# A change to a kernel

A Trainium2 kernel in raw Bass for eight cores. Each change is traced through the code before it is run; then its result is given, and at the end why.

## The inputs

From the reference program:

~~~python
kernel_name = 'mk_adj_resnorm_d1_adj_256_2a7fae'
_drawn_inputs = setup_inputs
def setup_inputs(seed: int = 0):
    np.random.seed(seed)
    _w = jnp.asarray
    def _rec_inputs():
        import jax
        import jax.numpy as jnp
        _gk = jax.random.key(seed)
        x = -0.0005207 + 1.001 * jax.random.normal(jax.random.fold_in(_gk, 1), (8, 2048, 256), jnp.float32)
        _w = (1.0 + jnp.arange(2048, dtype=jnp.float32)) ** -0.5
        _w = _w / _w.mean()
        _pij = jnp.clip(0.0078125 * _w[:, None] * _w[None, :], 0.0, 1.0)
        _a = jax.random.uniform(jax.random.fold_in(_gk, 2), (8, 2048, 2048)) < _pij
        adj = _a.astype(jnp.int32)
        return x, adj
    x, adj = _rec_inputs()
    def _L0_gnn_setup():
        import jax, jax.numpy as jnp
        import numpy as np
        B, N, D = (8, 1024, 256)
        H, HO = (4, 64)
        T = 5
        NEG = -1000000000.0
        EPS = 1e-06
        key = jax.random.key(seed)
        ks = jax.random.split(key, 6)
        nodes_embed = jax.random.normal(ks[0], (B, N, D), dtype=jnp.float32)
        node_adj = jax.random.randint(ks[1], (B, N, N), 0, T + 1)
        W = jax.random.normal(ks[2], (H, D, HO), dtype=jnp.float32) * (1.0 / np.sqrt(D))
        a_src = jax.random.normal(ks[3], (H, T, HO), dtype=jnp.float32) * 0.1
        a_dst = jax.random.normal(ks[4], (H, T, HO), dtype=jnp.float32) * 0.1
        bias = jnp.zeros((H, HO), dtype=jnp.float32)
        ln_gamma = jnp.ones((H, HO), dtype=jnp.float32)
        ln_beta = jnp.zeros((H, HO), dtype=jnp.float32)
        return {'nodes_embed': nodes_embed, 'node_adj': node_adj, 'W': W, 'a_src': a_src, 'a_dst': a_dst, 'bias': bias, 'ln_gamma': ln_gamma, 'ln_beta': ln_beta}
    _L0_gnn_all = _L0_gnn_setup()
    _L0_gnn_in = {k: v for k, v in _L0_gnn_all.items() if k in ('W', 'a_src', 'a_dst', 'bias', 'ln_gamma', 'ln_beta', )}
    del _L0_gnn_all
    return {
        "x": x,
        "adj": adj,
        "L0_gnn_W": _L0_gnn_in["W"],
        "L0_gnn_a_src": _L0_gnn_in["a_src"],
        "L0_gnn_a_dst": _L0_gnn_in["a_dst"],
        "L0_gnn_bias": _L0_gnn_in["bias"],
        "L0_gnn_ln_gamma": _L0_gnn_in["ln_gamma"],
        "L0_gnn_ln_beta": _L0_gnn_in["ln_beta"],
    }
def setup_inputs(seed=0):
    import zlib
    import numpy as np
    out = dict(_drawn_inputs(seed))
    spreads = {'L0_gnn_bias': (0.0, 0.1), 'L0_gnn_ln_gamma': (1.0, 0.2), 'L0_gnn_ln_beta': (0.0, 0.1)}
    factors = {}
    for name, (base, spread) in spreads.items():
        noise = np.random.default_rng([zlib.crc32(name.encode()), seed]).standard_normal(out[name].shape)
        drawn = base * np.exp(spread * noise) if base else spread * noise
        out[name] = jnp.asarray(drawn.astype(out[name].dtype))
    for name, factor in factors.items():
        out[name] = (out[name] * factor).astype(out[name].dtype)
    return out
~~~

## The kernel

This version passes the check below. Parts that the changes do not touch are left out, as marked.

~~~python
import numpy as np
from contextlib import ExitStack
import concourse.bass as bass
from concourse import mybir
F32 = mybir.dt.float32
F16 = mybir.dt.float16
BF16 = mybir.dt.bfloat16
F8 = mybir.dt.float8e4
U32 = mybir.dt.uint32
I32 = mybir.dt.int32
ALU = mybir.AluOpType
ACT = mybir.ActivationFunctionType
AX = mybir.AxisListType
CORES = 8
P = 128
EDGE4 = 0x38383838
NOT_EDGE4 = 0xC7C7C7C7
BIG = 2.0 ** 100
QUANTUM = 1.5 * 2.0 ** -40
SCALE = 4096.0
TINY = 2.0 ** -90
SLOPE = 0.01
EPS_HEAD = 1e-6
EPS_OUT = 1e-5
NEG = -1e9
SPAN_LIMIT = 11.0
LOW_LIMIT = 60.0
SIZE_LIMIT = 1e6
H_LIMIT = 15.9
HALVES = 2
WARM_BEATS = 80
ORDER = [(half, h) for half in range(2) for h in range(4)]
FEATURE_ORDER = list(range(8, 16)) + list(range(8))
OPERAND_ORDER = (0, 2, 1, 3)
MASK_SLOTS = 6
U_SLOTS = 4
SCORE_ROWS = 3
UNIT_STEPS = 28
OUT_STEPS = 4
FIRST_STORES = 16 * 4
class Steps:
    def __init__(self, sem):
        self.sem, self.base, self.n = sem, 0, 0
    def rebase(self, base):
        self.base, self.n = base, 0
    def chain(self, eng, ins):
        ins.then_inc(self.sem, 1)
        self.n += 1
        eng.wait_ge(self.sem, self.base + self.n)
def wait(eng, sem, value):
    if value > 0:
        eng.wait_ge(sem, value)
def adj_resnorm(nc, x, adj, x_cols, adj_cols, w, w_rows, w_cols, a_cols, a_src, a_dst, bias, gamma, beta, out):
    with nc.sbuf_tensor("flag", [1, 1], I32) as flag, nc.semaphore("y_out") as stored:
        fast_pass(nc, flag, stored, x, x_cols, adj_cols, w_rows, w_cols, a_cols, bias, gamma, beta, out)
        general_pass(nc, flag, stored, x, adj, w, a_src, a_dst, bias, gamma, beta, out)
def fast_pass(nc, flag, y_out, x, x_cols, adj_cols, w_rows, w_cols, a_cols, bias, gamma, beta, out):
    _, N, D = x.shape
    H, HO = gamma.shape
    KB = D // P
    TILES = N // P
    Q = TILES // 4
    HALF = N // HALVES
    HT = HALF // P
    UNITS = HALVES * H
    E1 = HO + 1
    SC = 2 * H
    WE = D + SC
    assert (N, D, H, HO) == (2048, 256, 4, 64) and TILES * SC == P
    TAIL = [(0, 4), (4, 4)]
    ctx = ExitStack()
    with ctx:
        def sb(name, shape, dt=F32):
            return ctx.enter_context(nc.sbuf_tensor(name, shape, dt))
        def sem(name):
            return ctx.enter_context(nc.semaphore(name))
# ... lines 77 to 83 left out
        xT = sb("xT", [P, Q, KB, 512])
        xr = xT[:].rearrange("p q k i -> p (q k i)").rearrange("p (t d) -> p t d", d=D)
# ... lines 86 to 100 left out
        betaB = sb("betaB", [P, D])
# ... lines 102 to 114 left out
        mv = sb("mv", [P, HT, 2])
        mvt = sb("mvt", [P, HT, 2])
        mvh = sb("mvh", [P, HT, 2])
        rs2 = sb("rs2", [P, HT])
        rst = sb("rst", [P, HT])
        rsh = sb("rsh", [P, HT])
        nmr = sb("nmr", [P, 2, HT])
        epsH = sb("epsH", [P, 1])
        epsO = sb("epsO", [P, 1])
# ... lines 124 to 130 left out
        acc = ctx.enter_context(nc.psum_tensor("acc", [P, 8, 512], F32))
        tiles = acc[:].rearrange("p b (t e) -> p (b t) e", t=2)
        SPREAD, MISC = 4, 6
        rows_d = nc.dram_tensor("score_rows", [P, P], F32).ap()
# ... lines 135 to 142 left out
        xr_in = [sem(f"xr_in{i}") for i in range(HALVES)]
# ... lines 144 to 173 left out
        used = sem("used")
# ... lines 175 to 177 left out
        ln1 = sem("ln1")
        res = sem("res")
        var2 = sem("var2")
        std2 = sem("std2")
        varh = sem("varh")
        stdh = sem("stdh")
        vart = sem("vart")
        stdt = sem("stdt")
        nm_done = sem("nm_done")
        y_done = sem("y_done")
        y_last = sem("y_last")
        v_step = sem("v_step")
        p_step = sem("p_step")
# ... lines 191 to 193 left out
        def words(t, i, w):
            return t[:, i:i + w].rearrange("p w i c -> p (w i c)").bitcast(U32)
        def edge_words(m, w=1):
            return words(Mt[:, m // Q], m % Q, w)
        def rows_of(t):
            return t[0].rearrange("(t p) d -> p t d", p=P)
        block = ctx.enter_context(nc.Block())
        @block.sync
        def _(sp):
            sp.dma_start(aa[:], a_cols.rearrange("i e g s -> (i e) g s")).then_inc(a_in, 16)
            for j in range(2):
                sp.dma_start(xT[:, j], x_cols[j]).then_inc(x_in[j], 16)
            sp.dma_start(We[:, :, 0:D], w_rows).then_inc(we_in, 16)
            for j in range(2, Q):
                sp.dma_start(xT[:, j], x_cols[j]).then_inc(x_in[j], 16)
            for dst, src in ((biasB, bias), (gammaB, gamma), (betaB, beta)):
                sp.dma_start(dst[:], src.rearrange("(o h) e -> o (h e)", o=1).to_broadcast([P, D])).then_inc(const_in, 16)
            sp.wait_ge(rows_set, 1)
            sp.dma_start(rows_d, rowsS[:]).then_inc(rows_out, 16)
            sp.wait_ge(rows_out, 16)
            flat = rows_d.rearrange("(h s t) p -> h s (t p)", h=H, s=2)
            def load_scores(n):
                half, h = ORDER[n]
                if n >= SCORE_ROWS:
                    sp.wait_ge(u_done, 4 * (n - SCORE_ROWS) + 4)
                src = flat[h, 0:1, half * HALF:(half + 1) * HALF]
                sp.dma_start(sB[:, n % SCORE_ROWS, :], src.to_broadcast([P, HALF])).then_inc(sB_in[n], 16)
            load_scores(2)
            load_scores(3)
            sp.wait_ge(h_full, TILES)
            sp.wait_ge(sB_full, 4)
            sp.wait_ge(x_summed, Q)
            for half in range(HALVES):
                sp.wait_ge(adj_in[2 * half + 5], 16)
                sp.dma_start(xr[:, half * HT:(half + 1) * HT, :], rows_of(x)[:, half * HT:(half + 1) * HT, :]
                             ).then_inc(xr_in[half], 16)
                load_scores(4 + half)
            for n in range(6, UNITS):
                load_scores(n)
            def store(ready, value, t0, nt):
                sp.wait_ge(ready, value)
                sp.dma_start(rows_of(out)[:, t0:t0 + nt, :], xr[:, t0:t0 + nt, :]).then_inc(y_out, 16)
            store(y_done, 1, 0, HT)
            store(y_done, 2, HT, 4)
            store(y_last, 1, HT + 4, 2)
            store(y_last, 2, HT + 6, 2)
        @block.gpsimd
        def _(pool):
            ps = Steps(p_step)
            G = nc.gpsimd
            def chain(ins):
                ps.chain(pool, ins)
            chain(G.memset(ident[:], 0.0))
            G.affine_select(out=ident[:], in_=ident[:], compare_op=ALU.not_equal, fill=1.0,
                            base=0, pattern=[[-1, P]], channel_multiplier=1).then_inc(made, 1)
            pool.wait_ge(made, 1)
            def load_edges(m):
                pool.dma_start(Mt[:, m // Q, m % Q], adj_cols[m]).then_inc(adj_in[m], 16)
            def operands(h, j, t0, nt):
                ts = slice(t0, t0 + nt)
                t = Tt[:, 0:nt]
                hi, lo = Xh[h][:, ts, 2 * E1 * j:2 * E1 * j + E1], Xh[h][:, ts, 2 * E1 * j + E1:2 * E1 * (j + 1)]
                factors = Bx[:, j, h, ts].unsqueeze(2).to_broadcast([P, nt, E1])
                chain(G.tensor_tensor(t, hx[:, ts, h, :], factors, ALU.mult))
                chain(G.tensor_scalar(hi, t, 1.0, 0.0, ALU.mult, ALU.add))
                return G.tensor_tensor(lo, t, hi, ALU.subtract)
            def residual_in(half):
                pool.wait_ge(xr_in[half], 16)
                for t in range(half * HT, (half + 1) * HT, 2):
                    v = xr[:, t:t + 2, :]
                    chain(G.tensor_tensor(v, v, betaB[:].unsqueeze(1).to_broadcast([P, 2, D]), ALU.add))
            def head_apply(n):
                half, h = ORDER[n]
                shape = [P, HT, HO]
                pool.wait_ge(ln1, n + 1)
                v = hx[:, half * HT:(half + 1) * HT, h, 0:HO]
                y = xr[:, half * HT:(half + 1) * HT, h * HO:(h + 1) * HO]
                chain(G.tensor_tensor(v, v, mv1[:, n, :, 0:1].to_broadcast(shape), ALU.subtract))
                chain(G.tensor_tensor(v, v, rs1[:, n].unsqueeze(2).to_broadcast(shape), ALU.mult))
                chain(G.tensor_tensor(v, v, gammaB[:, h * HO:(h + 1) * HO].unsqueeze(1).to_broadcast(shape), ALU.mult))
                G.tensor_tensor(y, y, v, ALU.add).then_inc(res, 1)
            pool.wait_ge(x_in[2], 16)
            for m in range(4):
                load_edges(m)
            pool.wait_ge(bx_done, 1)
            for i, q in enumerate(OPERAND_ORDER):
                pool.wait_ge(h_out, FEATURE_ORDER.index(4 * q + 3) + 1)
                chain(operands(0, 0, 4 * q, 4))
                operands(0, 1, 4 * q, 4).then_inc(x_prep0, 1)
                pool.wait_ge(x_prep0, i + 1)
            for h in range(1, H):
                for g in range(2):
                    if h < 3:
                        load_edges(2 + 2 * h + g)
                    chain(operands(h, 0, 8 * g, 8))
                    operands(h, 1, 8 * g, 8).then_inc(x_prep, 1)
                    pool.wait_ge(x_prep, 2 * (h - 1) + g + 1)
            pool.wait_ge(const_in, 16 * 3)
            residual_in(0)
            for n in range(4):
                head_apply(n)
            residual_in(1)
            for n in range(4, UNITS - 1):
                head_apply(n)
        @block.scalar
        def _(act):
            act.dma_start(wc[:], w_cols).then_inc(w_in, 16)
            def sum_features(j):
                act.wait_ge(x_in[j], 16)
                junk = Gm[:, j].rearrange("p i c -> p (i c)").bitcast(F32).rearrange("p (k i) -> p k i", k=KB)
                for kb in range(KB):
                    last = nc.scalar.activation(junk[:, kb], xT[:, j, kb, :], ACT.Copy,
                                                accum_out=xpart[:, kb, j:j + 1])
                last.then_inc(x_summed, 1)
            def compare(n, q):
                h, k = ORDER[n][1], 4 * n + q
                if n == 0:
                    act.wait_ge(d_done, q + 1)
                if q == 0:
                    if n < 2:
                        act.wait_ge(sB_set, 2 * n + 2)
                    else:
                        act.wait_ge(sB_in[n], 16)
                wait(act, gl_done, k + 1 - U_SLOTS)
                for c in range(4):
                    last = nc.scalar.activation(Us[:, q, :, c], sB[:, n % SCORE_ROWS, :], ACT.Relu,
                                                bias=dpos[:, h, 4 * q + c:4 * q + c + 1], scale=BIG, saturate=False)
                last.then_inc(u_done, 1)
            def deviation(src, dst, src_sem, dst_sem, value, eps):
                act.wait_ge(src_sem, value)
                nc.scalar.activation(dst, src, ACT.Sqrt, bias=eps[:, 0:1], scale=1.0).then_inc(dst_sem, 1)
            def head_deviation(n):
                deviation(mv1[:, n, :, 1], rs1[:, n], var1, std1, n + 1, epsH)
            def normalise(half, t0, nt, rs, value):
                act.wait_ge(nm_done, value)
                for t in range(t0, t0 + nt):
                    v = xr[:, half * HT + t, :]
                    last = nc.scalar.activation(v, v, ACT.Identity, bias=nmr[:, half, t:t + 1], scale=rs[:, t:t + 1])
                last.then_inc(y_done, 1)
            act.wait_ge(dset, 1)
            nc.scalar.activation(primed[:], epsH[:], ACT.Exp)
            for j in range(Q - 1):
                sum_features(j)
            for n in range(UNITS):
                for q in range(Q):
                    compare(n, q)
                    if (n, q) == (0, 0):
                        sum_features(Q - 1)
                    if (n, q) == (0, 2):
                        act.wait_ge(dd_done, 1)
                        for dst, src, scale in ((Bx[:, 0], dd[:], 1.0), (Bx[:, 1], dd[:], SLOPE), (rowf[:], sm[:], SLOPE - 1.0)):
                            nc.scalar.activation(dst, src, ACT.Exp, scale=scale).then_inc(exp_done, 1)
                    if 2 <= n < 7 and q == 3:
                        head_deviation(n - 2)
                    if (n, q) == (7, 2):
                        head_deviation(5)
                        deviation(mv[:, :, 1], rs2[:], var2, std2, 1, epsO)
            head_deviation(6)
            normalise(0, 0, HT, rs2, 1)
            for g, (t0, nt) in enumerate(TAIL):
                deviation(mvh[:, t0:t0 + nt, 1], rsh[:, t0:t0 + nt], varh, stdh, g + 1, epsH)
                deviation(mvt[:, t0:t0 + nt, 1], rst[:, t0:t0 + nt], vart, stdt, g + 1, epsO)
                if g == 0:
                    normalise(1, t0, nt, rst, 2)
        @block.tensor
        def _(pe):
            pe.wait_ge(ones_set, 1)
            for _ in range(WARM_BEATS):
                nc.tensor.matmul(acc[:, MISC + 1, 0:P], ones[:], ones[:], start=True, stop=True)
            pe.wait_ge(w_in, 16)
# ... lines 364 to 371 left out
            def spread_scores(h, c):
                pe.wait_ge(x_in[c], 16)
                for kb in range(KB):
                    w = We[:, kb, D + 2 * h:D + 2 * h + 1].to_broadcast([P, P])
                    last = nc.tensor.matmul(acc[:, SPREAD + c, :], w, xT[:, c, kb, :], start=(kb == 0), stop=(kb == KB - 1))
                last.then_inc(sB_full, 1)
# ... lines 378 to 384 left out
            def project(i):
                t = FEATURE_ORDER[i]
                cols = WE if t >= HT else D
                wait(pe, h_out, i - 3)
                pe.wait_ge(x_in[t // 4], 16)
                for kb in range(KB):
                    last = nc.tensor.matmul(acc[:, i % 4, 0:cols], xT[:, t // 4, kb, t % 4 * P:(t % 4 + 1) * P],
                                            We[:, kb, 0:cols], start=(kb == 0), stop=(kb == KB - 1))
                last.then_inc(h_full, 1)
# ... lines 394 to 406 left out
            nc.tensor.matmul(acc[:, MISC, 256:256 + 2 * SC], mx[:].to_broadcast([2 * SC, P]), ident[0:2 * SC, 0:2 * SC],
                             start=True, stop=True).then_inc(mx_spread, 1)
            project(10)
            project(11)
# ... lines 411 to 417 left out
                                        start=(kb == 0), stop=(kb == KB - 1))
            last.then_inc(mean_full, 1)
            for i in range(12, TILES):
                project(i)
            pe.wait_ge(h_out, TILES)
            pe.wait_ge(hs_done, 1)
            def sums(n, q):
                h, k = ORDER[n][1], 4 * n + q
                pe.wait_ge(gl_done, k + 1)
                if n == 0:
                    pe.wait_ge(x_prep0, max(OPERAND_ORDER.index(i) for i in range(q + 1)) + 1)
                elif n < H and q % 2 == 0:
                    pe.wait_ge(x_prep, 2 * (h - 1) + q // 2 + 1)
                if (n, q) == (1, 0):
                    pe.wait_ge(sB_set, 4)
                if q == 0:
                    wait(pe, acc_free, n - 1)
                for t in range(HT):
                    to = tiles[:, 8 * (n % 2) + t]
                    for c in range(4):
                        upper, lower = (m[:, k % MASK_SLOTS, t * P:(t + 1) * P, c] for m in (Gm, Lm))
                        v = Xh[h][:, 4 * q + c]
                        first = q == 0 and c == 0 and t % 2 == 0
                        nc.tensor.matmul(to[:, 0:E1], upper, v[:, 0:E1], start=first, stop=False, skip_group_check=True)
                        nc.tensor.matmul(to[:, 0:E1], upper, v[:, E1:2 * E1], start=False, stop=False, skip_group_check=True)
                        nc.tensor.matmul(to[:, E1:2 * E1], lower, v[:, 2 * E1:3 * E1], start=False, stop=False,
                                         skip_group_check=True)
                        last = nc.tensor.matmul(to[:, E1:2 * E1], lower, v[:, 3 * E1:4 * E1], start=False,
                                                stop=(q == Q - 1 and c == 3), skip_group_check=True)
                    if q == Q - 1:
                        last = nc.tensor.matmul(to[:, 0:E1], ones[:], hs[:, h, :], start=False, stop=True, skip_group_check=True)
                    if t % 4 == 3:
                        last.then_inc(used, 1)
            for n in range(UNITS):
                for q in range(Q):
                    sums(n, q)
            pe.wait_ge(flag_in, 1)
            pe.wait_ge(acc_free, UNITS - 1)
            nc.tensor.matmul(acc[0:1, 0, 0:1], guard[:, 0:1], guard[:, 1:2], start=True, stop=True).then_inc(flag_sum, 1)
        @block.vector
        def _(dve):
            vs = Steps(v_step)
            V = nc.vector
            def chain(ins):
                vs.chain(dve, ins)
            def take_scores(q):
                dve.wait_ge(s_full, q + 1)
                src = acc[:, MISC + q % 2, 0:4 * SC].rearrange("p (t h s) -> p h s t", t=4, h=H)
                V.tensor_scalar(sd[:, :, :, 4 * q:4 * q + 4], src, QUANTUM, QUANTUM, ALU.add, ALU.subtract).then_inc(s_out, 1)
                dve.wait_ge(s_out, q + 1)
                positions(q)
            def take_spread(h):
                for c in range(2):
                    dve.wait_ge(sB_full, 2 * h + c + 1)
                    V.tensor_scalar(sB[:, h, 512 * c:512 * (c + 1)], acc[:, SPREAD + c, :], QUANTUM, QUANTUM,
                                    ALU.add, ALU.subtract).then_inc(sB_set, 1)
            def positions(q):
                V.tensor_scalar(dpos[:, :, 4 * q:4 * q + 4], sd[:, :, 1, 4 * q:4 * q + 4], BIG, None, ALU.mult).then_inc(d_done, 1)
            def take_features(i):
# ... lines 477 to 482 left out
                last.then_inc(h_out, 1)
            def masks(n, q, w=2):
                m, k = ORDER[n][0] * Q + q, 4 * n + q
                slot = k % MASK_SLOTS
                for i in range(w):
                    dve.wait_ge(adj_in[m + i], 16)
                wait(dve, used, 2 * (k + w - 1 - MASK_SLOTS) + 2)
                dve.wait_ge(u_done, k + w)
                u = words(Us, q, w)
                V.tensor_tensor(words(Gm, slot, w), u, edge_words(m, w), ALU.bitwise_and)
                V.scalar_tensor_tensor(words(Lm, slot, w), u, 0xFFFFFFFF, edge_words(m, w), ALU.bitwise_xor,
                                       ALU.bitwise_and).then_inc(gl_done, w)
            def look(m):
                dve.wait_ge(adj_in[m], 16)
                chain(V.tensor_tensor(seen[:], edge_words(0) if m == 1 else seen[:], edge_words(m), ALU.bitwise_or))
            def evacuate(n, t0, nt):
                half, h = ORDER[n]
                a = tiles[:, 8 * (n % 2) + t0:8 * (n % 2) + t0 + nt]
                factors = rowf[:, h, half * HT + t0:half * HT + t0 + nt].unsqueeze(2).to_broadcast([P, nt, E1])
                w = low[:, t0:t0 + nt]
                dve.wait_ge(used, 8 * n + 6 + (t0 + nt) // 4)
                chain(V.tensor_tensor(w, a[:, :, E1:2 * E1], factors, ALU.mult))
                chain(V.tensor_tensor(a[:, :, 0:E1], a[:, :, 0:E1], w, ALU.add))
            def finish(n, t0, nt):
                half, h = ORDER[n]
                a = tiles[:, 8 * (n % 2) + t0:8 * (n % 2) + t0 + nt]
                v, r = a[:, :, 0:HO], rd[:, t0:t0 + nt]
                chain(V.reciprocal(r, a[:, :, HO]))
                chain(V.tensor_tensor(v, v, r.unsqueeze(2).to_broadcast([P, nt, HO]), ALU.mult))
                chain(V.tensor_tensor(v, v, biasB[:, h * HO:(h + 1) * HO].unsqueeze(1).to_broadcast([P, nt, HO]), ALU.add))
                dst = hx[:, half * HT + t0:half * HT + t0 + nt, h, 0:HO]
                last = V.scalar_tensor_tensor(dst, v, 0.0, dst, ALU.max, ALU.add)
                if n < UNITS - 1:
                    last.then_inc(acc_free, 1)
                    dve.wait_ge(acc_free, n + 1)
                else:
                    chain(last)
            def unit(n):
                evacuate(n, 0, HT)
                if n == 0:
                    dve.wait_ge(const_in, 16 * 3)
                finish(n, 0, HT)
            def head_stats(n):
                half, h = ORDER[n]
                for t in range(HT):
                    last = V.bn_stats(st[:, t, :], hx[:, half * HT + t, h, 0:HO])
                chain(last)
                for t in range(HT):
                    last = V.bn_aggr(mv1[:, n, t, :], st[:, t, :])
                last.then_inc(var1, 1)
            def head_factors(n):
                dve.wait_ge(std1, n + 1)
                V.reciprocal(rs1[:, n], rs1[:, n]).then_inc(ln1, 1)
            def out_stats(half, t0, nt, i, cols):
                for t in range(t0, t0 + nt):
                    last = V.bn_stats(st2[:, t, 6 * i:6 * i + 6], xr[:, half * HT + t, cols])
                chain(last)
            def out_variance(t0, nt, parts, m, var_sem, value):
                for t in range(t0, t0 + nt):
                    last = V.bn_aggr(m[:, t, :], st2[:, t, 0:6 * parts])
                last.then_inc(var_sem, 1)
                dve.wait_ge(var_sem, value)
            def out_factors(half, t0, nt, m, rs, std_sem, value):
                dve.wait_ge(std_sem, value)
                r = rs[:, t0:t0 + nt]
                chain(V.reciprocal(r, r))
                V.scalar_tensor_tensor(nmr[:, half, t0:t0 + nt], m[:, t0:t0 + nt, 0], -1.0, r, ALU.mult, ALU.mult
                                       ).then_inc(nm_done, 1)
            def largest(i, t0, nt):
                V.tensor_reduce(guard[:, 12 + i:13 + i], hx[:, t0:t0 + nt, :, 0:HO], AX.XYZ, ALU.max, apply_absolute_value=True)
# ... lines 553 to 558 left out
            def mean_first():
                dve.wait_ge(mean_full, 1)
                chain(V.tensor_scalar(hf[:, :, 0:HO], acc[:, MISC + 1, 0:D].rearrange("p (h e) -> p h e", h=H), TINY, None, ALU.mult))
                chain(V.tensor_copy(hpart[:], hf[:]))
            def mean_rest(i):
                chain(V.scalar_tensor_tensor(hf[:], hpart[:], place[:, i:i + 1], hf[:], ALU.mult, ALU.add))
                if i == 0:
                    chain(V.tensor_copy(hpart[:], hf[:]))
                else:
                    V.tensor_scalar(hs[:], hf[:], place[:, 2:3], None, ALU.mult).then_inc(hs_done, 1)
            def score_guard():
                V.tensor_tensor(guard[:, 4:8], mmb[:, 1:SC:2], mmb[:, SC + 1:2 * SC:2], ALU.add)
                chain(V.tensor_tensor(guard[:, 8:12], mmb[:, SC:2 * SC:2], mmb[:, 1:SC:2], ALU.subtract))
                V.tensor_reduce(viol[:, 3:4], guard[:, 12:15], AX.X, ALU.max)
                V.tensor_reduce(viol[:, 0:1], guard[:, 4:8], AX.X, ALU.max)
                V.tensor_reduce(viol[:, 1:2], guard[:, 8:12], AX.X, ALU.max)
                chain(V.tensor_reduce(viol[:, 2:3], mmb[:], AX.X, ALU.max))
                for i, limit in enumerate((SPAN_LIMIT, LOW_LIMIT, SIZE_LIMIT, H_LIMIT)):
                    last = V.tensor_scalar(viol[:, i:i + 1], viol[:, i:i + 1], limit, None, ALU.is_gt)
                chain(last)
            def edge_guard():
                chain(V.tensor_scalar(seen[:], seen[:], NOT_EDGE4, None, ALU.bitwise_and))
                chain(V.tensor_reduce(guard[:, 3:4], seen[:], AX.X, ALU.max))
                chain(V.tensor_scalar(guard[:, 3:4], guard[:, 3:4], 0.0, None, ALU.is_gt))
                chain(V.tensor_reduce(guard[:, 0:1], viol[:], AX.X, ALU.max))
                V.tensor_tensor(guard[:, 0:1], guard[:, 0:1], guard[:, 3:4], ALU.max).then_inc(flag_in, 1)
# ... lines 585 to 607 left out
            dve.wait_ge(x_summed, Q)
            V.tensor_reduce(xtot[:], xpart[:], AX.X, ALU.add).then_inc(xtot_done, 1)
            dve.wait_ge(xtot_done, 1)
            take_features(4)
# ... lines 612 to 618 left out
            V.tensor_reduce(pm[:, 0:SC], view, AX.X, ALU.max)
            V.tensor_reduce(pm[:, SC:2 * SC], view, AX.X, ALU.min, negate=True).then_inc(pm_done, 1)
            take_features(8)
            dve.wait_ge(pm_turned, 1)
# ... lines 623 to 629 left out
            V.tensor_tensor(dd[:], sd[:, :, 1, :], top, ALU.subtract)
            V.tensor_tensor(sm[:], sd[:, :, 0, :], top, ALU.add).then_inc(dd_done, 1)
            take_features(10)
            dve.wait_ge(exp_done, 2)
# ... lines 634 to 646 left out
            dve.wait_ge(h_out, TILES)
            largest(0, 0, 4)
            largest(1, 4, 4)
            largest(2, HT, HT)
            dve.wait_ge(exp_done, 3)
            for n in range(1, UNITS):
                if n >= 3:
                    head_factors(n - 3)
                masks(n, 0)
                if n == 1:
                    look(1)
                if n == 2:
                    score_guard()
                    look(2)
                if n == 3:
                    look(4)
                if n == 4:
                    look(6)
                if n == 7:
                    head_factors(5)
                    unit(6)
                    head_stats(6)
                masks(n, 2)
                if n < 7:
                    unit(n - 1)
                    head_stats(n - 1)
                if n == 2:
                    look(3)
                if n == 3:
                    look(5)
                if n == 4:
                    look(7)
                    edge_guard()
                if n == 6:
                    dve.wait_ge(res, 4)
                    out_stats(0, 0, HT, 0, slice(0, D))
                    out_variance(0, HT, 1, mv, var2, 1)
            head_factors(6)
            n, h = UNITS - 1, H - 1
            out_factors(0, 0, HT, mv, rs2, std2, 1)
            dve.wait_ge(res, 7)
            out_stats(1, 0, HT, 0, slice(0, h * HO))
            g_last = gammaB[:, h * HO:(h + 1) * HO]
            for g, (t0, nt) in enumerate(TAIL):
                ts = range(t0, t0 + nt)
                evacuate(n, t0, nt)
                finish(n, t0, nt)
                for t in ts:
                    last = V.bn_stats(st[:, t, :], hx[:, HT + t, h, 0:HO])
                chain(last)
                for t in ts:
                    last = V.bn_aggr(mvh[:, t, :], st[:, t, :])
                last.then_inc(varh, 1)
                dve.wait_ge(varh, g + 1)
                for t in ts:
                    v = hx[:, HT + t, h, 0:HO]
                    last = V.scalar_tensor_tensor(v, v, mvh[:, t, 0:1], g_last, ALU.subtract, ALU.mult)
                chain(last)
                dve.wait_ge(stdh, g + 1)
                chain(V.reciprocal(rsh[:, t0:t0 + nt], rsh[:, t0:t0 + nt]))
                for t in ts:
                    y = xr[:, HT + t, h * HO:(h + 1) * HO]
                    last = V.scalar_tensor_tensor(y, hx[:, HT + t, h, 0:HO], rsh[:, t:t + 1], y, ALU.mult, ALU.add)
                chain(last)
                out_stats(1, t0, nt, 1, slice(h * HO, D))
                out_variance(t0, nt, 2, mvt, vart, g + 1)
                out_factors(1, t0, nt, mvt, rst, stdt, g + 1)
            dve.wait_ge(nm_done, 1 + len(TAIL))
            for t in ts:
                v = xr[:, HT + t, :]
                last = V.tensor_scalar(v, v, rst[:, t:t + 1], nmr[:, 1, t:t + 1], ALU.mult, ALU.add)
                if t % 2 == 1:
                    last.then_inc(y_last, 1)
            dve.wait_ge(flag_sum, 1)
            V.tensor_copy(flag[:], acc[0:1, 0, 0:1]).then_inc(flag_set, 1)
def general_pass(nc, flag, stored, x, adj, w, a_src, a_dst, bias, gamma, beta, out):
    NB, N, D = x.shape
    H, _, HO = w.shape
    TY = a_src.shape[1]
    KB = D // P
    TILES = N // P
    ES = 2 * TY
    SC = H * ES
    ctx = ExitStack()
    with ctx:
        def sb(name, shape, dt=F32):
            return ctx.enter_context(nc.sbuf_tensor("g_" + name, shape, dt))
        def psum(name, shape):
            return ctx.enter_context(nc.psum_tensor("g_" + name, shape, F32))
        def sem(name):
            return ctx.enter_context(nc.semaphore("g_" + name))
# ... lines 738 to 749 left out
        xT = sb("xT", [P, KB, P])
# ... lines 751 to 757 left out
        betaB = sb("betaB", [P, D])
# ... lines 759 to 766 left out
        mv = sb("mv", [P, 2])
# ... lines 768 to 772 left out
        rows_d = nc.dram_tensor("all_score_rows", [SC, N], F32).ap()
        const_in, x_in, adj_in, ed_in, xr_in = (sem(n) for n in ("const_in", "x_in", "adj_in", "ed_in", "xr_in"))
# ... lines 775 to 792 left out
        y_done = sem("y_done")
# ... lines 794 to 796 left out
        def settled(eng):
            eng.sem_inc(settled_at, 1)
        def tile_of(t, b, r):
            return t[b, r * P:(r + 1) * P]
        def units(b, unit):
            for h in range(H):
                for r in range(TILES):
                    unit(b * (H * TILES) + (r + h * TILES), h, r)
        block = ctx.enter_context(nc.Block())
        @block.sync
        def _(sp):
            with sp.If(sp.value_load(flag[0:1, 0:1]) != 0):
                sp.wait_ge(stored, FIRST_STORES)
                for kb in range(KB):
                    sp.dma_start(Wf[:, kb], w[:, kb * P:(kb + 1) * P, :].rearrange("h p e -> p h e")
                                 ).then_inc(const_in, 16)
                for h in range(H):
                    for s, a in enumerate((a_src, a_dst)):
                        at = h * ES + s * TY
                        sp.dma_start(aa[at:at + TY, :], a[h]).then_inc(const_in, 16)
                for dst, src in ((gammaB, gamma), (betaB, beta), (biasB, bias)):
                    sp.dma_start(dst[:], src.rearrange("(o h) e -> o (h e)", o=1).to_broadcast([P, D])
                                 ).then_inc(const_in, 16)
                sp.sem_inc(rows_free, 1)
                for b in range(NB):
                    for t in range(TILES):
                        v = b * TILES + t
                        sp.wait_ge(x_turned, v + 1)
                        settled(sp)
                        sp.dma_start(xin[:], tile_of(x, b, t)).then_inc(x_in, 16)
                    sp.wait_ge(h_taken, (b + 1) * TILES + 1)
                    sp.dma_start(rows_d, rows[:]).then_inc(rows_out, 16)
                    sp.wait_ge(rows_out, (b + 1) * 16)
                    sp.sem_inc(rows_free, 1)
                    for h in range(H):
                        sp.wait_ge(w_done, b * (H * TILES) + (h * TILES + 1))
                        src = rows_d[h * ES + TY:(h + 1) * ES].rearrange("(o t) n -> o (t n)", o=1)
                        sp.dma_start(dB[:].rearrange("p t n -> p (t n)"), src.to_broadcast([P, TY * N])).then_inc(ed_in, 16)
                        for r in range(TILES):
                            sp.wait_ge(adj_taken, b * (H * TILES) + (r + h * TILES) + 1)
                            settled(sp)
                            sp.dma_start(adjI[:], tile_of(adj, b, r)).then_inc(adj_in, 16)
                    for r in range(TILES):
                        v = b * TILES + r
                        sp.wait_ge(x_turned, (b + 1) * TILES + 1)
                        settled(sp)
                        sp.dma_start(xin[:], tile_of(x, b, r)).then_inc(xr_in, 16)
                        sp.wait_ge(y_done, v + 1)
                        settled(sp)
                        sp.dma_start(tile_of(out, b, r), y[:]).then_inc(y_out, 16)
                        sp.wait_ge(y_out, (v + 1) * 16)
                        settled(sp)
                sp.wait_ge(y_out, NB * TILES * 16)
            sp.wait_ge(stored, FIRST_STORES)
            sp.nop()
        @block.gpsimd
        def _(pool):
            with pool.If(pool.value_load(flag[0:1, 0:1]) != 0):
                pool.wait_ge(stored, FIRST_STORES)
                nc.gpsimd.memset(ident[:], 0.0)
                nc.gpsimd.memset(mhalf[:], -0.5).then_inc(start_step, 1)
                pool.wait_ge(start_step, 1)
                nc.gpsimd.affine_select(out=ident[:], in_=ident[:], compare_op=ALU.not_equal, fill=1.0,
                                        base=0, pattern=[[-1, P]], channel_multiplier=1).then_inc(made, 1)
                pool.wait_ge(made, 1)
                def rstd(index, src_sem, dst_sem):
                    pool.wait_ge(src_sem, index + 1)
                    nc.gpsimd.tensor_tensor(rs[:], vv[:], mhalf[:], ALU.pow).then_inc(dst_sem, 1)
                for b in range(NB):
                    units(b, lambda u, h, r: rstd(u, var_done, rs_done))
                    for r in range(TILES):
                        rstd(b * TILES + r, var2_done, rs2_done)
            pool.nop()
        @block.scalar
        def _(act):
            with act.If(act.value_load(flag[0:1, 0:1]) != 0):
                act.wait_ge(stored, FIRST_STORES)
                def unit(u, h, r):
                    act.wait_ge(w_done, u + 2)
                    nc.scalar.activation(prob[:], wt[:], ACT.Exp, bias=nmax[:, 0:1], scale=1.0,
                                         accum_out=den[:, 0:1]).then_inc(p_done, 1)
                    act.wait_ge(pt_full, u + 1)
                    nc.scalar.copy(probT[:], tr[:].rearrange("p b i -> p (b i)")).then_inc(pt_out, 1)
                for b in range(NB):
                    units(b, unit)
            act.nop()
        @block.tensor
        def _(pe):
            with pe.If(pe.value_load(flag[0:1, 0:1]) != 0):
                pe.wait_ge(stored, FIRST_STORES)
                pe.sem_inc(x_turned, 1)
                pe.wait_ge(made, 1)
                pe.wait_ge(const_in, 16 * (KB + 2 * H + 3))
                for kb in range(KB):
                    for h in range(H):
                        nc.tensor.transpose(tr[0:HO, kb, h * P:(h + 1) * P], Wf[:, kb, h, :], ident[:])
                nc.tensor.transpose(tr[0:HO, KB, 0:SC], aa[:], ident[0:SC, 0:SC]).then_inc(w_turned, 1)
                pe.wait_ge(w_taken, 1)
                for kb in range(KB):
                    for h in range(H):
                        at = kb * SC + h * ES
                        last = nc.tensor.matmul(pr[:, 0, at:at + ES], wT[:, kb, h * P:(h + 1) * P],
                                                aT[:, h * ES:(h + 1) * ES], start=True, stop=True)
                last.then_inc(we_full, 1)
                pe.wait_ge(we_done, 1)
                def project(v):
                    pe.wait_ge(x_in, (v + 1) * 16)
                    for kb in range(KB):
                        last = nc.tensor.transpose(tr[:, 0, kb * P:(kb + 1) * P], xin[:, kb * P:(kb + 1) * P], ident[:])
                    last.then_inc(x_turned, 1)
                    pe.wait_ge(xT_done, v + 1)
                    for kb in range(KB):
                        flags = dict(start=(kb == 0), stop=(kb == KB - 1))
                        nc.tensor.matmul(pr[:, 0, 0:D], xT[:, kb], Wf[:, kb].rearrange("p h e -> p (h e)"), **flags)
                    for kb in range(KB):
                        flags = dict(start=(kb == 0), stop=(kb == KB - 1))
                        nc.tensor.matmul(pr[:, 1, 0:SC], xT[:, kb], Ws[:, kb], **flags)
                    for kb in range(KB):
                        flags = dict(start=(kb == 0), stop=(kb == KB - 1))
                        last = nc.tensor.matmul(ao[0:SC, 0:P], Ws[:, kb], xT[:, kb], **flags)
                    last.then_inc(h_full, 1)
                def unit(u, h, r):
                    pe.wait_ge(p_done, u + 1)
                    for t in range(TILES):
                        last = nc.tensor.transpose(tr[:, t // 4, t % 4 * P:(t % 4 + 1) * P], prob[:, t * P:(t + 1) * P], ident[:])
                    last.then_inc(pt_full, 1)
                    pe.wait_ge(pt_out, u + 1)
                    for t in range(TILES):
                        last = nc.tensor.matmul(ao[:, 0:HO], probT[:, t * P:(t + 1) * P], hx[:, t, h, :],
                                                start=(t == 0), stop=(t == TILES - 1))
                    last.then_inc(o_full, 1)
                for b in range(NB):
                    for t in range(TILES):
                        pe.wait_ge(h_taken, b * TILES + t + 1)
                        project(b * TILES + t)
                    units(b, unit)
            pe.nop()
        @block.vector
        def _(dve):
            V = nc.vector
# ... lines 937 to 952 left out
                def unit(s, u, h, r):
                    dve.wait_ge(adj_in, (u + 1) * 16)
                    V.tensor_copy(adjF[:], adjI[:]).then_inc(adj_taken, 1)
                    s.chain(dve, V.tensor_copy(es[:], sc[:, bass.ds(r, 1), h * ES:h * ES + TY].rearrange("p o t -> p (o t)")))
                    dve.wait_ge(adj_taken, u + 2)
                    for t in range(TY):
                        to = wt if t == 0 else part
                        s.chain(dve, V.tensor_scalar(part[:], dB[:, t, :], es[:, t:t + 1], None, ALU.add))
                        s.chain(dve, V.scalar_tensor_tensor(to[:], adjF[:], t + 1.0, part[:], ALU.is_equal, ALU.mult))
                        if t:
                            s.chain(dve, V.tensor_tensor(wt[:], wt[:], part[:], ALU.add))
                    s.chain(dve, V.scalar_tensor_tensor(wt[:], wt[:], SLOPE, wt[:], ALU.mult, ALU.max))
                    s.chain(dve, V.tensor_scalar(part[:], adjF[:], 0.0, NEG, ALU.is_equal, ALU.mult))
                    s.chain(dve, V.tensor_tensor(wt[:], wt[:], part[:], ALU.add))
                    V.tensor_reduce(nmax[:], wt[:], AX.X, ALU.max, negate=True).then_inc(w_done, 1)
                    dve.wait_ge(o_full, u + 1)
                    s.chain(dve, V.reciprocal(den[:], den[:]))
                    s.chain(dve, V.tensor_scalar(o[:], ao[:, 0:HO], den[:, 0:1], None, ALU.mult))
                    s.chain(dve, V.tensor_tensor(o[:], o[:], biasB[:, h * HO:(h + 1) * HO], ALU.add))
                    s.chain(dve, V.tensor_scalar(o[:], o[:], 0.0, None, ALU.max))
                    own = hx[:, bass.ds(r, 1), h, :].rearrange("p o e -> p (o e)")
                    s.chain(dve, V.tensor_tensor(o[:], o[:], own, ALU.add))
                    norm(s, o, HO, EPS_HEAD, u, var_done, rs_done)
                    s.chain(dve, V.tensor_tensor(o[:], o[:], gammaB[:, h * HO:(h + 1) * HO], ALU.mult))
                    dst = ho[:, bass.ds(r, 1), h * HO:(h + 1) * HO].rearrange("p o e -> p (o e)")
                    s.chain(dve, V.tensor_tensor(dst, o[:], betaB[:, h * HO:(h + 1) * HO], ALU.add))
                    assert s.n == UNIT_STEPS, s.n
# ... lines 980 to 1011 left out
def build_program(nc, shapes):
    args = [nc.dram_tensor(name, shape, dt, kind="ExternalInput").ap() for name, (shape, dt) in shapes.items()]
    out = nc.dram_tensor("out", shapes["x"][0], F32, kind="ExternalOutput").ap()
    adj_resnorm(nc, *args, out)
def kernel(x, adj, L0_gnn_W, L0_gnn_a_src, L0_gnn_a_dst, L0_gnn_bias, L0_gnn_ln_gamma, L0_gnn_ln_beta):
# ... lines 1017 to 1019 left out
    _, N, D = x.shape
    H, _, HO = w.shape
    KB, HALF = D // P, N // HALVES
    Q = N // (4 * P)
# ... lines 1024 to 1036 left out
    res = run_bass_kernel_spmd(nc, maps, core_ids=list(range(CORES)))
    return np.concatenate([res.results[c]["out"] for c in range(CORES)], axis=0)
~~~

## The check

Each version is built for the chip and then run in the instruction-level simulator with its race detector on. The run must end, and the outputs must be finite and agree with the reference within bounds. A version can fail by a data race, a semaphore race, a deadlock, NaN or inf, wrong values, a read of memory that it has not written, or a refusal by the build. The simulator fills memory that was never written with NaN and refuses most reads of bytes that still belong to an earlier tile.

## Change 1, to the kernel above

~~~diff
--- before.py
+++ after.py
@@ -197,7 +197,7 @@
             return words(Mt[:, m // Q], m % Q, w)
         def rows_of(t):
             return t[0].rearrange("(t p) d -> p t d", p=P)
-        block = ctx.enter_context(nc.Block())
+        block = ctx.enter_context(nc.Block(no_gpsimd_drain=True))
         @block.sync
         def _(sp):
             sp.dma_start(aa[:], a_cols.rearrange("i e g s -> (i e) g s")).then_inc(a_in, 16)
@@ -236,7 +236,7 @@
             store(y_done, 1, 0, HT)
             store(y_done, 2, HT, 4)
             store(y_last, 1, HT + 4, 2)
-            store(y_last, 2, HT + 6, 2)
+            store(y_done, 3, HT + 6, 2)
         @block.gpsimd
         def _(pool):
             ps = Steps(p_step)
@@ -257,15 +257,19 @@
                 chain(G.tensor_tensor(t, hx[:, ts, h, :], factors, ALU.mult))
                 chain(G.tensor_scalar(hi, t, 1.0, 0.0, ALU.mult, ALU.add))
                 return G.tensor_tensor(lo, t, hi, ALU.subtract)
-            def residual_in(half):
-                pool.wait_ge(xr_in[half], 16)
-                for t in range(half * HT, (half + 1) * HT, 2):
-                    v = xr[:, t:t + 2, :]
-                    chain(G.tensor_tensor(v, v, betaB[:].unsqueeze(1).to_broadcast([P, 2, D]), ALU.add))
+            def shift(n):
+                half, h = ORDER[n]
+                cols = slice(h * HO, (h + 1) * HO)
+                y = xr[:, half * HT:(half + 1) * HT, cols]
+                chain(G.tensor_tensor(y, y, betaB[:, cols].unsqueeze(1).to_broadcast([P, HT, HO]), ALU.add))
             def head_apply(n):
                 half, h = ORDER[n]
                 shape = [P, HT, HO]
+                pool.wait_ge(xr_in[half], 16)
                 pool.wait_ge(ln1, n + 1)
+                if n == 4:
+                    shift(UNITS - 1)
+                shift(n)
                 v = hx[:, half * HT:(half + 1) * HT, h, 0:HO]
                 y = xr[:, half * HT:(half + 1) * HT, h * HO:(h + 1) * HO]
                 chain(G.tensor_tensor(v, v, mv1[:, n, :, 0:1].to_broadcast(shape), ALU.subtract))
@@ -289,11 +293,7 @@
                     operands(h, 1, 8 * g, 8).then_inc(x_prep, 1)
                     pool.wait_ge(x_prep, 2 * (h - 1) + g + 1)
             pool.wait_ge(const_in, 16 * 3)
-            residual_in(0)
-            for n in range(4):
-                head_apply(n)
-            residual_in(1)
-            for n in range(4, UNITS - 1):
+            for n in range(UNITS - 1):
                 head_apply(n)
         @block.scalar
         def _(act):
@@ -329,7 +329,7 @@
                 for t in range(t0, t0 + nt):
                     v = xr[:, half * HT + t, :]
                     last = nc.scalar.activation(v, v, ACT.Identity, bias=nmr[:, half, t:t + 1], scale=rs[:, t:t + 1])
-                last.then_inc(y_done, 1)
+                return last
             act.wait_ge(dset, 1)
             nc.scalar.activation(primed[:], epsH[:], ACT.Exp)
             for j in range(Q - 1):
@@ -345,16 +345,17 @@
                             nc.scalar.activation(dst, src, ACT.Exp, scale=scale).then_inc(exp_done, 1)
                     if 2 <= n < 7 and q == 3:
                         head_deviation(n - 2)
-                    if (n, q) == (7, 2):
-                        head_deviation(5)
-                        deviation(mv[:, :, 1], rs2[:], var2, std2, 1, epsO)
+            head_deviation(5)
             head_deviation(6)
-            normalise(0, 0, HT, rs2, 1)
-            for g, (t0, nt) in enumerate(TAIL):
-                deviation(mvh[:, t0:t0 + nt, 1], rsh[:, t0:t0 + nt], varh, stdh, g + 1, epsH)
-                deviation(mvt[:, t0:t0 + nt, 1], rst[:, t0:t0 + nt], vart, stdt, g + 1, epsO)
-                if g == 0:
-                    normalise(1, t0, nt, rst, 2)
+            deviation(mv[:, :, 1], rs2[:], var2, std2, 1, epsO)
+            deviation(mvh[:, 0:4, 1], rsh[:, 0:4], varh, stdh, 1, epsH)
+            normalise(0, 0, 6, rs2, 1)
+            deviation(mvt[:, 0:4, 1], rst[:, 0:4], vart, stdt, 1, epsO)
+            normalise(0, 6, 2, rs2, 1).then_inc(y_done, 1)
+            normalise(1, 0, 4, rst, 2).then_inc(y_done, 1)
+            deviation(mvh[:, 4:8, 1], rsh[:, 4:8], varh, stdh, 2, epsH)
+            deviation(mvt[:, 4:8, 1], rst[:, 4:8], vart, stdt, 2, epsO)
+            normalise(1, 6, 2, rst, 3).then_inc(y_done, 1)
         @block.tensor
         def _(pe):
             pe.wait_ge(ones_set, 1)
@@ -421,7 +422,7 @@
                 project(i)
             pe.wait_ge(h_out, TILES)
             pe.wait_ge(hs_done, 1)
-            def sums(n, q):
+            def sums(n, q, tiles_of=range(HT)):
                 h, k = ORDER[n][1], 4 * n + q
                 pe.wait_ge(gl_done, k + 1)
                 if n == 0:
@@ -432,7 +433,7 @@
                     pe.wait_ge(sB_set, 4)
                 if q == 0:
                     wait(pe, acc_free, n - 1)
-                for t in range(HT):
+                for t in tiles_of:
                     to = tiles[:, 8 * (n % 2) + t]
                     for c in range(4):
                         upper, lower = (m[:, k % MASK_SLOTS, t * P:(t + 1) * P, c] for m in (Gm, Lm))
@@ -448,9 +449,14 @@
                         last = nc.tensor.matmul(to[:, 0:E1], ones[:], hs[:, h, :], start=False, stop=True, skip_group_check=True)
                     if t % 4 == 3:
                         last.then_inc(used, 1)
-            for n in range(UNITS):
+            for n in range(UNITS - 1):
                 for q in range(Q):
                     sums(n, q)
+            for q in range(2):
+                sums(UNITS - 1, q)
+            for t0, nt in TAIL:
+                for q in range(2, Q):
+                    sums(UNITS - 1, q, range(t0, t0 + nt))
             pe.wait_ge(flag_in, 1)
             pe.wait_ge(acc_free, UNITS - 1)
             nc.tensor.matmul(acc[0:1, 0, 0:1], guard[:, 0:1], guard[:, 1:2], start=True, stop=True).then_inc(flag_sum, 1)
@@ -500,7 +506,7 @@
                 a = tiles[:, 8 * (n % 2) + t0:8 * (n % 2) + t0 + nt]
                 factors = rowf[:, h, half * HT + t0:half * HT + t0 + nt].unsqueeze(2).to_broadcast([P, nt, E1])
                 w = low[:, t0:t0 + nt]
-                dve.wait_ge(used, 8 * n + 6 + (t0 + nt) // 4)
+                dve.wait_ge(used, 8 * n + (8 if t0 + nt == HT else 6))
                 chain(V.tensor_tensor(w, a[:, :, E1:2 * E1], factors, ALU.mult))
                 chain(V.tensor_tensor(a[:, :, 0:E1], a[:, :, 0:E1], w, ALU.add))
             def finish(n, t0, nt):
@@ -650,47 +656,39 @@
             largest(2, HT, HT)
             dve.wait_ge(exp_done, 3)
             for n in range(1, UNITS):
-                if n >= 3:
-                    head_factors(n - 3)
                 masks(n, 0)
                 if n == 1:
                     look(1)
                 if n == 2:
                     score_guard()
                     look(2)
+                    look(3)
+                masks(n, 2)
+                if n == 2:
+                    look(4)
+                    look(5)
                 if n == 3:
-                    look(4)
-                if n == 4:
                     look(6)
-                if n == 7:
-                    head_factors(5)
-                    unit(6)
-                    head_stats(6)
-                masks(n, 2)
-                if n < 7:
-                    unit(n - 1)
-                    head_stats(n - 1)
-                if n == 2:
-                    look(3)
-                if n == 3:
-                    look(5)
-                if n == 4:
                     look(7)
                     edge_guard()
-                if n == 6:
-                    dve.wait_ge(res, 4)
-                    out_stats(0, 0, HT, 0, slice(0, D))
-                    out_variance(0, HT, 1, mv, var2, 1)
+                if n >= 2:
+                    head_factors(n - 2)
+                unit(n - 1)
+                head_stats(n - 1)
+            dve.wait_ge(res, 4)
+            out_stats(0, 0, HT, 0, slice(0, D))
             head_factors(6)
+            out_variance(0, HT, 1, mv, var2, 1)
             n, h = UNITS - 1, H - 1
-            out_factors(0, 0, HT, mv, rs2, std2, 1)
-            dve.wait_ge(res, 7)
-            out_stats(1, 0, HT, 0, slice(0, h * HO))
             g_last = gammaB[:, h * HO:(h + 1) * HO]
             for g, (t0, nt) in enumerate(TAIL):
                 ts = range(t0, t0 + nt)
                 evacuate(n, t0, nt)
+                if g == 1:
+                    out_factors(1, 0, t0, mvt, rst, stdt, 1)
                 finish(n, t0, nt)
+                if g == 0:
+                    out_factors(0, 0, HT, mv, rs2, std2, 1)
                 for t in ts:
                     last = V.bn_stats(st[:, t, :], hx[:, HT + t, h, 0:HO])
                 chain(last)
@@ -708,15 +706,17 @@
                     y = xr[:, HT + t, h * HO:(h + 1) * HO]
                     last = V.scalar_tensor_tensor(y, hx[:, HT + t, h, 0:HO], rsh[:, t:t + 1], y, ALU.mult, ALU.add)
                 chain(last)
+                if g == 0:
+                    dve.wait_ge(res, 7)
+                out_stats(1, t0, nt, 0, slice(0, h * HO))
                 out_stats(1, t0, nt, 1, slice(h * HO, D))
                 out_variance(t0, nt, 2, mvt, vart, g + 1)
-                out_factors(1, t0, nt, mvt, rst, stdt, g + 1)
-            dve.wait_ge(nm_done, 1 + len(TAIL))
-            for t in ts:
+            out_factors(1, t0, nt, mvt, rst, stdt, 2)
+            dve.wait_ge(nm_done, 3)
+            for t in range(4, 6):
                 v = xr[:, HT + t, :]
                 last = V.tensor_scalar(v, v, rst[:, t:t + 1], nmr[:, 1, t:t + 1], ALU.mult, ALU.add)
-                if t % 2 == 1:
-                    last.then_inc(y_last, 1)
+            last.then_inc(y_last, 1)
             dve.wait_ge(flag_sum, 1)
             V.tensor_copy(flag[:], acc[0:1, 0, 0:1]).then_inc(flag_set, 1)
 def general_pass(nc, flag, stored, x, adj, w, a_src, a_dst, bias, gamma, beta, out):
~~~

### Trace

1. The diff, in order.
 - Fast block: `nc.Block(no_gpsimd_drain=True)`.
 - SP: the last store waits `y_done` 3 instead of `y_last` 2.
 - Pool: `residual_in` is removed and `shift(n)` added, which writes `xr` column slices from `betaB`. `head_apply` waits `xr_in[half]`, and at `n == 4` it also runs `shift(UNITS - 1)`.
 - ScalarE: `normalise` returns its last instruction, and the tail is reordered.
 - PE: unit 7's steps q = 2, 3 are split by `TAIL`; `used` increments move.
 - DVE `evacuate`: new `used` thresholds. Main loop: `head_factors(n - 2)`, `unit`, `head_stats` and the `look` calls move. Tail: `out_factors`, `out_stats` and the `res` 7 wait move; the final loop covers tiles 4 and 5.

2. Block flag. Are Pool's transfers unfinished at the block's end? Its only DMAs are the eight `load_edges`. DVE waits on `adj_in[m]` for each m in `masks` and `look`. Pool's last compute increments `res` to 7, which DVE waits for. The Trainium skill does not say what the flag does, and nothing printed rests on it.

3. PE and `used`. Each full `sums` adds 2, at t = 3 and t = 7. Units 0 to 6 give 56; unit 7's q = 0, 1 give 60. The first part (t 0..3) adds one at q = 2 (61) and one at q = 3 (62); the second part adds 63 and 64. `evacuate(7, 0, 4)` waits 8*7+6 = 62 and `evacuate(7, 4, 4)` waits 64, both exact. Whole units wait 8n+8.
 - Mask slots: `masks(7, 2)` has k = 30 and waits 2*(30+1-6)+2 = 52, so k = 24, 25 are read. No later mask overwrites k = 30, 31.

4. PSUM banks at that split. Unit 7 uses tiles 8..15, two per bank: t 0..3 are banks 4, 5 and t 4..7 are banks 6, 7. DVE works on 4, 5 while PE writes 6, 7, so no bank is shared. The `first` flag occurs only at q == 0, which still precedes everything else in unit 7.

5. Main loop, as a deadlock question. At n = 2, `masks(2, 0)` and `masks(2, 2)` need `u_done` 12, supplied by compare(2, 3), which stands before `head_deviation(0)`. That waits `var1` 1, from `head_stats(0)` in trip 1. `head_factors(0)` then waits `std1` 1. At n = 6, `head_factors(4)` needs `std1` 5 from `head_deviation(4)`. At n = 7, `head_factors(5)` needs `std1` 6; ScalarE runs `head_deviation(5)` after compare(7, 3), with `var1` 6 from trip 6. `unit(6)` raises `acc_free` to 7.
 - PE's unit n needs `acc_free` n-1. `unit(n-2)` ran in trip n-1 and waited only for unit n-2's sums (`unit(0)` also for `const_in` 48). No cycle.

6. `look` order: 1 at n = 1; 2, 3, 4, 5 at n = 2; 6, 7 at n = 3, then `edge_guard`. Each waits `adj_in[m]`. Pool loads 0..3 first, 4 and 5 at h = 1, 6 and 7 at h = 2, with no wait on DVE in that loop. `viol` comes from `score_guard` at n = 2, before `edge_guard`.

7. Tail handshake. DVE: `res` 4, stats of half 0, `head_factors(6)`, `var2` 1; evacuate and finish; `out_factors(0, ...)` waits `std2` 1 and gives `nm_done` 1; `varh` 1, wait `stdh` 1; `vart` 1. ScalarE: `std2`, `stdh` 1, normalise tiles 0..5, `stdt` 1, tiles 6, 7 (`y_done` 1), then `nm_done` 2. DVE at g = 1 waits `stdt` 1 and gives `nm_done` 2, so ScalarE normalises tiles 8..11 (`y_done` 2). Then `varh` 2, `stdh` 2, `vart` 2, `stdt` 2, `nm_done` 3, `y_done` 3. Every wait is met.
 - Stores: half 0 on `y_done` 1, tiles 8..11 on 2, 12..13 on `y_last` 1, 14..15 on `y_done` 3. Four stores make `y_out` 64, equal to `FIRST_STORES`. All sixteen tiles are normalised once.

8. Moved `res` 7 wait against Pool's new `shift`. ORDER[7] is (1, 3), so `shift(UNITS - 1)` does `chain(G.tensor_tensor(y, y, betaB[...]...))` on `xr[:, 8:16, 192:256]`, inside head_apply(4), after `pool.wait_ge(xr_in[half], 16)` and `ln1` 5. The next increment another engine can see is head_apply(4)'s `res` to 5; `p_step` is waited only by Pool.
 - DVE at g = 0 runs `V.scalar_tensor_tensor(y, hx[...], rsh[...], y, ALU.mult, ALU.add)` with `y = xr[:, HT + t, h * HO:(h + 1) * HO]`, t 0..3: `xr[:, 8:12, 192:256]`, read and written. Those are Pool's bytes.
 - Which wait puts the Pool write first? The earlier code had `dve.wait_ge(res, 7)` before the `TAIL` loop. Now `if g == 0: dve.wait_ge(res, 7)` stands after these instructions and their `chain(last)`.

9. Could another wait carry that order? DVE's waits between `res` 4 and the access are:
 - `std1`, `std2`, `stdh`: ScalarE, whose waits here are `var1`, `var2`, `varh` from DVE, and earlier `sB_in`, `gl_done`, `x_in`, and `dset`, `d_done`, `sB_set`, `dd_done` from DVE.
 - `used` 62: PE, whose last Pool waits are `x_prep0` and `x_prep`, incremented before any `head_apply`.
 - `var1`, `var2`, `varh`, `v_step`: DVE itself.
 `res` 4 covers head_apply(0..3), while `shift(7)` comes in the next call. `ln1` points from DVE to Pool, the wrong direction. SP's `sB_in[5]` to `sB_in[7]` complete DMAs issued after the half-1 residual load, but at most they show that load complete; they say nothing of Pool's `shift(7)`.
 - The engines run in parallel and synchronise only through semaphores, as the Trainium skill's architecture page says. Pool may be late in head_apply(4) while DVE adds into the same bytes; one update can be lost.

10. Remaining places. At g = 1 the same access follows `res` 7. `out_stats(1, ...)` on columns 0..191 follows `res` 7 at both g. `shift(n)` for n = 0..6 stays within Pool and is covered by `res`. `betaB` is covered by `const_in` 48 on Pool. ScalarE's normalise of half 1 follows `nm_done` 2, hence `res` 7.

11. Weighing. The handshakes, `used` counts, banks and stores close. One access stands open: DVE's g = 0 residual add on `xr[:, 8:12, 192:256]` against Pool's `shift(7)`. Timing would likely put Pool first, so the values may well be right, but nothing orders the accesses and the race detector is on. The forecast is a data race.

Verdict before the run: it fails with a data race (chance of passing: 9 in 100).

### Result

The version failed with a data race.

~~~text
RaceCondition: Single-core race (core 0)
READ(xT) without proper synchronization with prior op WRITE(xT) which is Pool instruction #96, but this READ is only synchronized with Pool instructions through #95.
Prior Instruction I-279 :  PL TensorTensor wait:S[ln1]>=5 out=[dt.float32@xT_set+2240:[[4096, 128], [256, 8], [1, 64]]] in=[dt.float32@xT_set+2240:[[4096, 128], [256, 8], [1, 64]], dt.float32@betaB_set+192:[[256, 128], [0, 8], [1, 64]]] op=AluOpType.add  update:S[p_step]++1
Current Instruction I-5488 : DVE TensorScalarPtr wait:S[v_step]>=75 out=[dt.float32@xT_set+2240:[[4096, 128], [1, 64]]] in=[dt.float32@hx_set+2275:[[4160, 128], [1, 64]], dt.float32@rsh_set:[[8, 128], [1, 1]], dt.float32@xT_set+2240:[[4096, 128], [1, 64]]] op0=AluOpType.mult reverse0=False op1=AluOpType.add reverse1=False apply_transpose=False is_tensor_scalar_addr=False is_scalar_tensor_tensor=True is_tensor_tensor_scan=False negate_second_output=False 
~~~

## Trying a fix

Steps 8 and 9 found this fault. I-279 is `shift(UNITS - 1)`, Pool #96, released by `ln1` 5; I-5488 is DVE's g = 0 residual add, covered through #95. Both touch offset 2240 = 8*256 + 192. A repair must order #96 first; `res` 5 does, leaving `res` 7 where the change put it.

~~~diff
--- before.py
+++ after.py
@@ -703,4 +703,6 @@
                 dve.wait_ge(stdh, g + 1)
                 chain(V.reciprocal(rsh[:, t0:t0 + nt], rsh[:, t0:t0 + nt]))
+                if g == 0:
+                    dve.wait_ge(res, 5)
                 for t in ts:
                     y = xr[:, HT + t, h * HO:(h + 1) * HO]
~~~

Pool waits `xr_in[1]` and chains `shift(7)` before the instruction that raises `res` to 5, so the new wait orders both the residual load and the shift. `ln1` 5 comes from trip 6, so no cycle arises. Pool's heads 5 and 6 may still run, but on columns 64 to 191 only, disjoint from 192 to 255. The risk is a second race in the rearranged tail; its other waits appear closed. Chance of passing: 90 in 100.

The patched version passed the check.

The run confirms that waiting for `res` 5 removes the reported race and exposes no other in the simulator; the patched version was not run on a chip. The patch cures the fault and adds little order. It gives up only the overlap of DVE's first tail update with the rest of `head_apply(4)`, while the later `res` 7 wait stays where the change moved it. The g = 1 update already follows that wait, so no second place needs mending.

## Why change 1 failed

Engines are ordered only through semaphores, as the architecture page of the Trainium skill says, and the race message reports that DVE's read is ordered only after Pool's work through #95. Before the change, the `res` 7 wait ahead of the `TAIL` loop protected DVE's update. A chip is exposed too: two engines read and write the same bytes with no order, so an addition can be lost. How often is not run.

The trace in hindsight. The forecast was right. Step 8 decided it, by naming the shift's bytes, the DVE update and the moved wait; step 9 excluded the other waits.

One entry in step 9 is false: it lists `var1` among DVE's waits, but the printed DVE code only increments `var1`, and ScalarE waits for it. The verdict does not turn on that entry.

The result settles the doubt in step 9 whether another semaphore carried the order: none did. Step 2 left the effect of `no_gpsimd_drain=True` open. The patched version passes without touching it, though that settles nothing about a chip. Step 11's guess that timing would put Pool first holds in the simulator, whose report names Pool's write as the prior one; on a chip it is not run. The verdict rested on no left-out line.

To carry over. When a wait is moved later past an access, check whether any work on another engine that the wait covered, old or newly placed, touches the same bytes with a write on either side. If so, find the count of a semaphore that first covers that work, and wait for it before the access unless another wait already orders the two.
